# Gated bidirectional decayed averaging with a quantised GELU feed-forward and residual

A Trainium2 kernel in raw Bass, and a series of changes to it. Each change is traced through the code, then its result is given.

For each block `n` (a batch entry and one half of its sequence) the vector engine clips exponentials, runs forward and backward `tensor_tensor_scan`s over `EK` and `EKV`, gates, divides, and with the scalar engine writes `CT` tiles of `mix`; in the fast pass the feed-forward part of the block whose `mix` is ready is interleaved with this work. The tensor engine multiplies `mix` by `w1` into `h_ps`, the scalar engine quantises to `q16` and applies Gelu, whose result ends in `act`, and a second matmul fills `y_ps`, to which `result` adds the residual tile held in `xy`. The sync engine loads `V`, `R`, `VP`, weights and residual tiles and stores the sums, using two `xy` slots and two ring slots for each weight matrix. The weights are first cast to float16, and are compared with their originals during the fast pass; a flag computed at the end of the fast pass selects a float32 pass, `general_block`, on the engines that take part. Counting semaphores order every transfer between engines, and most waits name the tile, step or block count that must have been reached.

## The inputs

The reference program's inputs, by name, type and shape:

~~~text
x: float32 [4, 1024, 1024]
fside_BxSxS_0: float32 [4, 1024, 1024]
cond_512: float32 [4, 256]
L0_cond_w: float32 [1024]
L0_cond_u: float32 [1024]
L0_ffn_W1: float32 [4096, 1024]
L0_ffn_W2: float32 [1024, 4096]
~~~

## The kernel

This version passes the check below.

~~~python
from contextlib import ExitStack
import concourse.bass as bass
from concourse import mybir
P = 128
ALU = mybir.AluOpType
ACT = mybir.ActivationFunctionType
F16 = mybir.dt.float16
F32 = mybir.dt.float32
I16 = mybir.dt.int16
I32 = mybir.dt.int32
AX_X = mybir.AxisListType.X
CLIP = 30.0
EXP_CLIP = 10686474581524.463
DEN_MIN = 1e-8
QSTEP = 0.1
OUT_SCALE = 64.0
ACT_SCALE = 16.0
V_LIMIT = 1000.0
def adaln_ffn_kernel(nc, x, fside, cond, w, u, w1, w2, out):
    B, HALVES, CT, _, T = x.shape
    TD = cond.shape[1]
    STEPS = w1.shape[0]
    DT = w2.shape[0]
    FT = w2.shape[2]
    FPS = FT // STEPS
    BLOCKS = B * HALVES
    ITER = STEPS // 2
    CHUNK = FPS * CT * P
    PIECE = CHUNK // ITER
    assert DT == STEPS == CT and HALVES == 2 and FPS == 4 and CHUNK == FT * P
    with ExitStack() as ctx:
        def sb(name, shape, dt):
            return ctx.enter_context(nc.sbuf_tensor(name, shape, dt))
        def sem(name):
            return ctx.enter_context(nc.semaphore(name))
        w1_half = nc.dram_tensor("w1_half", [STEPS, P, CHUNK], F16).ap()
        w2_half = nc.dram_tensor("w2_half", [DT, P, CHUNK], F16).ap()
        w1_full = w1.rearrange("s p j c m -> s p (j c m)")
        w2_full = w2.rearrange("s p f m -> s p (f m)")
        w_ring = sb("w_ring", [P, 4, CHUNK], F16)
        act = sb("act", [P, FT, 2, T], F16)
        mix = sb("mix", [P, 2, CT, 2, T], F16)
        w1_ring = w_ring[:, 0:2, :].rearrange("p s (j c m) -> p s j c m", j=FPS, c=CT)
        w2_ring = w_ring[:, 2:4, :].rearrange("p s (f m) -> p s f m", f=FT)
        w_gen = w_ring[:, :, :].bitcast(F32).rearrange("p (s a) n -> p s (a n)", s=2)
        w1_gen = w_gen.rearrange("p s (j c m) -> p s j c m", j=FPS, c=CT)
        w2_gen = w_gen.rearrange("p s (f m) -> p s f m", f=FT)
        act_gen = act[:, :, :, :].bitcast(F32).rearrange("p f a t -> p f (a t)")
        mix_gen = mix[:, :, :, :, :].bitcast(F32).rearrange("p s c a t -> p s c (a t)")
        V = sb("V", [P, T], F32)
        R = sb("R", [P, T], F32)
        EK = sb("EK", [P, T], F32)
        BON = sb("BON", [P, T], F32)
        EKV = sb("EKV", [P, T], F32)
        NUM = sb("NUM", [P, T], F32)
        DEN = sb("DEN", [P, T], F32)
        VP = sb("VP", [P, T], F32)
        EKP = sb("EKP", [P, T], F32)
        EKVP = sb("EKVP", [P, T], F32)
        carry = sb("carry", [P, 2, CT], F32)
        q16 = sb("q16", [P, 2, T], I16)
        a32 = sb("a32", [P, 4, T], F32)
        xy = sb("xy", [P, 2, T], F32)
        chk_full = sb("chk_full", [P, PIECE], F32)
        chk_half = sb("chk_half", [P, PIECE], F16)
        w_sb = sb("w_sb", [P, CT], F32)
        u_sb = sb("u_sb", [P, CT], F32)
        cond_sb = sb("cond_sb", [P, B, TD], F32)
        tsum = sb("tsum", [P, B], F32)
        tf = sb("tf", [P, B], F32)
        dfac = sb("dfac", [P, B], F32)
        ogain = sb("ogain", [P, B], F32)
        ogain_gen = sb("ogain_gen", [P, B], F32)
        decay = sb("decay", [P, B, CT], F32)
        bad = sb("bad", [P, BLOCKS * 2 * ITER], F32)
        vsum = sb("vsum", [P, BLOCKS * CT], F32)
        verdict = sb("verdict", [P, 4], F32)
        ones = sb("ones", [P, 1], F32)
        flag = sb("flag", [1, 1], I32)
        h_ps = [ctx.enter_context(nc.psum_tensor(f"h_ps{j}", [P, T], F32)) for j in range(FPS)]
        y_ps = [ctx.enter_context(nc.psum_tensor(f"y_ps{j}", [P, T], F32)) for j in range(2)]
        f_ps = ctx.enter_context(nc.psum_tensor("f_ps", [P, 1], F32))
        s_const = sem("s_const")
        s_setup = sem("s_setup")
        s_w1cast = sem("s_w1cast")
        s_w2cast = sem("s_w2cast")
        s_v = sem("s_v")
        s_r = sem("s_r")
        s_vp = sem("s_vp")
        s_exps = sem("s_exps")
        s_expp = sem("s_expp")
        s_tanh = sem("s_tanh")
        s_ekp = sem("s_ekp")
        s_ekvp = sem("s_ekvp")
        s_denp = sem("s_denp")
        s_nump = sem("s_nump")
        s_ek = sem("s_ek")
        s_ekv = sem("s_ekv")
        s_bon = sem("s_bon")
        s_vchk = sem("s_vchk")
        s_vbon = sem("s_vbon")
        s_nfwd = sem("s_nfwd")
        s_dfwd = sem("s_dfwd")
        s_nbwd = sem("s_nbwd")
        s_dbwd = sem("s_dbwd")
        s_carry = sem("s_carry")
        s_num1 = sem("s_num1")
        s_den1 = sem("s_den1")
        s_num2 = sem("s_num2")
        s_den2 = sem("s_den2")
        s_den3 = sem("s_den3")
        s_rcp = sem("s_rcp")
        s_gate = sem("s_gate")
        s_out = sem("s_out")
        s_mixhi = sem("s_mixhi")
        s_mix = sem("s_mix")
        s_w1 = [sem(f"s_w1_{k}") for k in range(2)]
        s_w2 = [sem(f"s_w2_{k}") for k in range(2)]
        s_wgen = [sem(f"s_wgen_{k}") for k in range(2)]
        s_h = sem("s_h")
        s_q = [sem(f"s_q{j}") for j in range(FPS)]
        s_gelu = [sem(f"s_gelu{j}") for j in range(FPS)]
        s_ahi = [sem(f"s_ahi{j}") for j in range(FPS)]
        s_alo = [sem(f"s_alo{j}") for j in range(FPS)]
        s_y = sem("s_y")
        s_x = [sem(f"s_x{k}") for k in range(2)]
        s_res = [sem(f"s_res{k}") for k in range(2)]
        s_store = [sem(f"s_store{k}") for k in range(2)]
        s_chkload = sem("s_chkload")
        s_chk = sem("s_chk")
        s_vote = sem("s_vote")
        s_votes = sem("s_votes")
        s_flag = sem("s_flag")
        block = ctx.enter_context(nc.Block())
        def each_block(eng, do_block, first):
            with eng.Fori(0, B - 1) as b:
                do_block(first + 2 * b, b, b, 0)
                do_block(first + 2 * b + 1, b, b + 1, 1)
            do_block(first + BLOCKS - 2, B - 1, B - 1, 0)
            do_block(first + BLOCKS - 1, B - 1, None, 1)
        @block.sync
        def _(sp):
            sp.dma_start(w_sb[:], w).then_inc(s_const, 16)
            sp.dma_start(u_sb[:], u).then_inc(s_const, 16)
            sp.dma_start(cond_sb[:, :, :].rearrange("p b t -> p (b t)"),
                         cond.rearrange("(o b) t -> o (b t)", o=1).to_broadcast([P, B * TD])).then_inc(s_const, 16)
            def load_tile(g, pg, b, late, c):
                if late:
                    sp.wait_ge(s_ekvp, pg)
                    sp.dma_start(VP[:, :], fside[b, 0, c]).then_inc(s_vp, 16)
                v_from, r_from = fside[b, int(late), c], x[b, int(late), c]
                sp.wait_ge(s_gate, g)
                sp.dma_start(R[:, :], r_from).then_inc(s_r, 16)
                sp.dma_start(V[:, :], v_from).then_inc(s_v, 16)
            def load_check(n, phase, i):
                full, half = ((w1_full, w1_half), (w2_full, w2_half))[phase]
                sp.wait_ge(s_chk, 2 * ITER * n + ITER * phase + i)
                sp.dma_start(chk_full[:, :], full[n].rearrange("p (i m) -> i p m", i=ITER)[i]).then_inc(s_chkload, 16)
                sp.dma_start(chk_half[:, :], half[n].rearrange("p (i m) -> i p m", i=ITER)[i]).then_inc(s_chkload, 16)
            for c in range(CT):
                load_tile(c, c, 0, True, c)
            sp.wait_ge(s_w1cast, 16 * STEPS)
            for k in range(2):
                sp.dma_start(w_ring[:, k, :], w1_half[k]).then_inc(s_w1[k], 16)
            sp.wait_ge(s_w2cast, 16 * DT)
            for k in range(2):
                sp.dma_start(w_ring[:, 2 + k, :], w2_half[k]).then_inc(s_w2[k], 16)
            def residual(n, b, slot, i, k):
                sp.wait_ge(s_store[k], 16 * (ITER * n + i))
                sp.dma_start(xy[:, k, :], x[b, 1 - slot, 2 * i + k]).then_inc(s_x[k], 16)
            def store(n, b, slot, i, k):
                sp.wait_ge(s_res[k], ITER * n + i + 1)
                sp.dma_start(out[b, 1 - slot, 2 * i + k], xy[:, k, :]).then_inc(s_store[k], 16)
            def ffn_block(n, b, next_b, slot):
                for i in range(ITER):
                    if next_b is not None:
                        load_tile(CT * (n + 1) + i, CT * next_b + i, next_b, slot == 1, i)
                    if i == 0:
                        for k in range(2):
                            residual(n, b, slot, 0, k)
                    for k in range(2):
                        s = 2 * i + k
                        if not (next_b is None and i == ITER - 1):
                            sp.wait_ge(s_h, FT * n + FPS * (s + 1))
                            sp.dma_start(w_ring[:, k, :], w1_half[(s + 2) % STEPS]).then_inc(s_w1[k], 16)
                        if k == 0:
                            load_check(n, 0, i)
                for i in range(ITER):
                    if next_b is not None:
                        c = ITER + i
                        load_tile(CT * (n + 1) + c, CT * next_b + c, next_b, slot == 1, c)
                    for k in range(2):
                        d = 2 * i + k
                        if not (next_b is None and i == ITER - 1):
                            sp.wait_ge(s_y, DT * n + d + 1)
                            sp.dma_start(w_ring[:, 2 + k, :], w2_half[(d + 2) % DT]).then_inc(s_w2[k], 16)
                        if k == 0:
                            load_check(n, 1, i)
                        store(n, b, slot, i, k)
                        if i + 1 < ITER:
                            residual(n, b, slot, i + 1, k)
            each_block(sp, ffn_block, 0)
            for k in range(2):
                sp.wait_ge(s_store[k], 16 * ITER * BLOCKS)
            def general_block(n, b, next_b, slot):
                for c in range(CT):
                    load_tile(CT * n + c, CT * (B + b) + c, b, slot == 0, c)
                for k in range(2):
                    residual(n, b, slot, 0, k)
                for t in range(STEPS + DT):
                    k = t % 2
                    m = n - BLOCKS
                    if t < 2:
                        sp.wait_ge(s_y, DT * n)
                    elif t < STEPS + 2:
                        sp.wait_ge(s_h, FT * n + FPS * (t - 1))
                    else:
                        sp.wait_ge(s_y, DT * n + (t - STEPS - 1))
                    src = w1_full[t] if t < STEPS else w2_full[t - STEPS]
                    sp.dma_start(w_gen[:, k, :], src).then_inc(s_wgen[k], 16)
                    if t >= STEPS + 2:
                        d = t - STEPS - 2
                        store(n, b, slot, d // 2, k)
                        residual(n, b, slot, d // 2 + 1, k)
                for d in (DT - 2, DT - 1):
                    store(n, b, slot, d // 2, d % 2)
            sp.wait_ge(s_flag, 1)
            needs_general = sp.value_load(flag[0:1, 0:1], min_val=0, max_val=1)
            with sp.If(needs_general > 0):
                each_block(sp, general_block, BLOCKS)
                for k in range(2):
                    sp.wait_ge(s_store[k], 16 * ITER * 2 * BLOCKS)
        @block.gpsimd
        def _(pool):
            for c in range(STEPS):
                pool.dma_start(w1_half[c], w1_full[c]).then_inc(s_w1cast, 16)
            for d in range(DT):
                pool.dma_start(w2_half[d], w2_full[d]).then_inc(s_w2cast, 16)
            pool.wait_ge(s_w1cast, 16 * STEPS)
            pool.wait_ge(s_w2cast, 16 * DT)
        @block.tensor
        def _(pe):
            def hidden(n, i, weights, parts, loaded):
                pe.wait_ge(s_mix, CT * (n + 1))
                for k in range(2):
                    loaded(k)
                    for j in range(FPS):
                        pe.wait_ge(s_q[j], STEPS * n + 2 * i + k)
                        for c in range(CT):
                            for p, rhs in enumerate(parts(c)):
                                mm = pe.matmul(h_ps[j][:, :], weights[:, k, j, c, :], rhs,
                                               start=(c == 0 and p == 0),
                                               stop=(c == CT - 1 and p == len(parts(c)) - 1))
                        mm.then_inc(s_h, 1)
            def output(n, i, weights, parts, loaded, s_act):
                for k in range(2):
                    loaded(k)
                    pe.wait_ge(s_res[k], ITER * n + i)
                    for f in range(FT):
                        if k == 0:
                            pe.wait_ge(s_act[f % FPS], STEPS * n + f // FPS + 1)
                        for p, rhs in enumerate(parts(f)):
                            mm = pe.matmul(y_ps[k][:, :], weights[:, k, f, :], rhs,
                                           start=(f == 0 and p == 0),
                                           stop=(f == FT - 1 and p == len(parts(f)) - 1))
                    mm.then_inc(s_y, 1)
            def ffn_block(n, b, next_b, slot):
                with pe.Fori(0, ITER) as i:
                    hidden(n, i, w1_ring, lambda c: [mix[:, slot, c, p, :] for p in range(2)],
                           lambda k: pe.wait_ge(s_w1[k], 16 * (ITER * n + i + 1)))
                with pe.Fori(0, ITER) as i:
                    output(n, i, w2_ring, lambda f: [act[:, f, p, :] for p in range(2)],
                           lambda k: pe.wait_ge(s_w2[k], 16 * (ITER * n + i + 1)), s_alo)
            each_block(pe, ffn_block, 0)
            pe.wait_ge(s_vote, 5)
            pe.matmul(f_ps[0:1, 0:1], verdict[:, 3:4], ones[:, :], start=True, stop=True).then_inc(s_votes, 1)
            def general_block(n, b, next_b, slot):
                m = n - BLOCKS
                with pe.Fori(0, ITER) as i:
                    hidden(n, i, w1_gen, lambda c: [mix_gen[:, slot, c, :]],
                           lambda k: pe.wait_ge(s_wgen[k], 16 * (2 * ITER * m + i + 1)))
                with pe.Fori(0, ITER) as i:
                    output(n, i, w2_gen, lambda f: [act_gen[:, f, :]],
                           lambda k: pe.wait_ge(s_wgen[k], 16 * (2 * ITER * m + ITER + i + 1)), s_gelu)
            pe.wait_ge(s_flag, 1)
            needs_general = pe.value_load(flag[0:1, 0:1], min_val=0, max_val=1)
            with pe.If(needs_general > 0):
                each_block(pe, general_block, BLOCKS)
        @block.scalar
        def _(act_e):
            act_e.wait_ge(s_const, 48)
            nc.scalar.activation(w_sb[:, :], w_sb[:, :], ACT.Exp).then_inc(s_setup, 1)
            act_e.wait_ge(s_setup, 1)
            nc.scalar.activation(w_sb[:, :], w_sb[:, :], ACT.Exp, scale=-1.0).then_inc(s_setup, 1)
            act_e.wait_ge(s_setup, 3)
            nc.scalar.activation(tf[:, :], tsum[:, :], ACT.Tanh, scale=0.5).then_inc(s_setup, 1)
            def exps(g, pg, late, c):
                if late:
                    act_e.wait_ge(s_vp, 16 * (pg + 1))
                    act_e.wait_ge(s_dfwd, g)
                    nc.scalar.activation(EKP[:, :], VP[:, :], ACT.Exp).then_inc(s_expp, 1)
                act_e.wait_ge(s_v, 16 * (g + 1))
                act_e.wait_ge(s_den1, g)
                nc.scalar.activation(EK[:, :], V[:, :], ACT.Exp).then_inc(s_exps, 1)
                act_e.wait_ge(s_den2, g)
                nc.scalar.activation(BON[:, :], V[:, :], ACT.Exp, bias=u_sb[:, bass.ds(c, 1)]).then_inc(s_exps, 1)
            def tanh(g):
                act_e.wait_ge(s_r, 16 * (g + 1))
                nc.scalar.activation(R[:, :], R[:, :], ACT.Tanh, scale=0.5).then_inc(s_tanh, 1)
            def mix_hi(g, slot, c, used):
                act_e.wait_ge(s_out, g + 1)
                act_e.wait_ge(s_h, used)
                nc.scalar.activation(mix[:, slot, c, 0, :], NUM[:, :], ACT.Copy).then_inc(s_mixhi, 1)
            def quantise(n, i, p, scale):
                for t in (2 * p, 2 * p + 1):
                    j = t % FPS
                    act_e.wait_ge(s_h, FT * n + 2 * FPS * i + t + 1)
                    nc.scalar.activation(q16[:, t % 2, :], h_ps[j][:, :], ACT.Copy, scale=scale).then_inc(s_q[j], 1)
            def gelus(n, i, p):
                for t in (2 * p, 2 * p + 1):
                    j, s = t % FPS, STEPS * n + 2 * i + t // FPS
                    act_e.wait_ge(s_q[j], s + 1)
                    act_e.wait_ge(s_alo[j], s)
                    nc.scalar.activation(a32[:, j, :], q16[:, t % 2, :], ACT.Gelu_apprx_tanh, scale=QSTEP).then_inc(s_gelu[j], 1)
            def act_hi(n, i, p):
                for t in (2 * p, 2 * p + 1):
                    j, s = t % FPS, STEPS * n + 2 * i + t // FPS
                    act_e.wait_ge(s_gelu[j], s + 1)
                    nc.scalar.activation(act[:, 2 * FPS * i + t, 0, :], a32[:, j, :], ACT.Copy, scale=ACT_SCALE).then_inc(s_ahi[j], 1)
            with act_e.Fori(0, CT) as c:
                exps(c, c, True, c)
                tanh(c)
                mix_hi(c, 0, c, 0)
            def ffn_block(n, b, next_b, slot):
                late = slot == 1
                with act_e.Fori(0, ITER) as i:
                    g, pg = CT * (n + 1) + i, None if next_b is None else CT * next_b + i
                    for p in range(FPS):
                        quantise(n, i, p, 1.0 / QSTEP / OUT_SCALE)
                        gelus(n, i, p)
                        act_hi(n, i, p)
                        if p == 0 and next_b is not None:
                            exps(g, pg, late, i)
                        if p == 1 and next_b is not None:
                            tanh(g)
                    if next_b is not None:
                        mix_hi(g, 1 - slot, i, FT * n)
                if next_b is not None:
                    with act_e.Fori(0, ITER) as i:
                        g = CT * (n + 1) + ITER + i
                        exps(g, CT * next_b + ITER + i, late, ITER + i)
                        tanh(g)
                        mix_hi(g, 1 - slot, ITER + i, FT * n)
            each_block(act_e, ffn_block, 0)
            def general_block(n, b, next_b, slot):
                with act_e.Fori(0, CT) as c:
                    exps(CT * n + c, CT * (B + b) + c, slot == 0, c)
                    tanh(CT * n + c)
                with act_e.Fori(0, ITER) as i:
                    for p in range(FPS):
                        for t in (2 * p, 2 * p + 1):
                            j = (t - 2) % FPS
                            act_e.wait_ge(s_gelu[j], STEPS * n + 2 * i + ((t - 2) // FPS + 1 if t >= 2 else 0))
                        quantise(n, i, p, 1.0 / QSTEP)
                        for t in (2 * p, 2 * p + 1):
                            j, s = t % FPS, STEPS * n + 2 * i + t // FPS
                            act_e.wait_ge(s_q[j], s + 1)
                            nc.scalar.activation(act_gen[:, 2 * FPS * i + t, :], q16[:, t % 2, :],
                                                 ACT.Gelu_apprx_tanh, scale=QSTEP).then_inc(s_gelu[j], 1)
            act_e.wait_ge(s_flag, 1)
            needs_general = act_e.value_load(flag[0:1, 0:1], min_val=0, max_val=1)
            with act_e.If(needs_general > 0):
                each_block(act_e, general_block, BLOCKS)
        @block.vector
        def _(dve):
            v = nc.vector
            v.memset(ones[:, :], 1.0)
            dve.wait_ge(s_const, 48)
            dve.wait_ge(s_setup, 2)
            v.reduce_sum(tsum[:, :], cond_sb[:, :, :], AX_X).then_inc(s_setup, 1)
            dve.wait_ge(s_setup, 4)
            v.tensor_scalar(tf[:, :], tf[:, :], 0.5, 0.5, ALU.mult, ALU.add).then_inc(s_setup, 1)
            dve.wait_ge(s_setup, 5)
            v.tensor_scalar(dfac[:, :], tf[:, :], 0.5, 0.5, ALU.mult, ALU.add).then_inc(s_setup, 1)
            v.tensor_scalar(ogain_gen[:, :], tf[:, :], 0.2, 0.8, ALU.mult, ALU.add).then_inc(s_setup, 1)
            dve.wait_ge(s_setup, 7)
            v.tensor_scalar(ogain_gen[:, :], ogain_gen[:, :], 0.5, None, ALU.mult).then_inc(s_setup, 1)
            dve.wait_ge(s_setup, 8)
            v.tensor_scalar(ogain[:, :], ogain_gen[:, :], OUT_SCALE, None, ALU.mult).then_inc(s_setup, 1)
            for b in range(B):
                v.tensor_scalar(decay[:, b, :], w_sb[:, :], dfac[:, b:b + 1], None, ALU.mult).then_inc(s_setup, 1)
            dve.wait_ge(s_setup, 9 + B)
            def dec(b, c):
                return decay[:, b, bass.ds(c, 1)].to_broadcast([P, T])
            def prefix(g, pg, b, c):
                dve.wait_ge(s_expp, pg + 1)
                dve.wait_ge(s_dfwd, g)
                v.tensor_scalar(EKP[:, :], EKP[:, :], EXP_CLIP, None, ALU.min).then_inc(s_ekp, 1)
                dve.wait_ge(s_ekp, pg + 1)
                v.tensor_tensor(EKVP[:, :], EKP[:, :], VP[:, :], ALU.mult).then_inc(s_ekvp, 1)
                dve.wait_ge(s_ekvp, pg + 1)
                v.tensor_tensor_scan(EKP[:, :], dec(b, c), EKP[:, :], 0.0, ALU.mult, ALU.add).then_inc(s_denp, 1)
                v.tensor_tensor_scan(EKVP[:, :], dec(b, c), EKVP[:, :], 0.0, ALU.mult, ALU.add).then_inc(s_nump, 1)
            def weigh(g):
                dve.wait_ge(s_exps, 2 * g + 1)
                dve.wait_ge(s_mix, g)
                v.tensor_scalar(EK[:, :], EK[:, :], EXP_CLIP, None, ALU.min).then_inc(s_ek, 1)
                v.scalar_tensor_tensor(out=EKV[:, :], in0=V[:, :], scalar=1.0, in1=V[:, :], op0=ALU.mult, op1=ALU.mult,
                                       accum_out=vsum[:, bass.ds(g, 1)]).then_inc(s_vchk, 1)
                dve.wait_ge(s_ek, g + 1)
                dve.wait_ge(s_vchk, g + 1)
                v.tensor_tensor(EKV[:, :], EK[:, :], V[:, :], ALU.mult).then_inc(s_ekv, 1)
                dve.wait_ge(s_exps, 2 * g + 2)
                v.scalar_tensor_tensor(out=BON[:, :], in0=BON[:, :], scalar=EXP_CLIP, in1=EK[:, :],
                                       op0=ALU.min, op1=ALU.subtract).then_inc(s_bon, 1)
            def forward(g, pg, late, b, c):
                n0 = EKVP[:, T - 1:T] if late else 0.0
                d0 = EKP[:, T - 1:T] if late else 0.0
                if late:
                    dve.wait_ge(s_denp, pg + 1)
                    dve.wait_ge(s_nump, pg + 1)
                dve.wait_ge(s_ekv, g + 1)
                v.tensor_tensor_scan(NUM[:, :], dec(b, c), EKV[:, :], n0, ALU.mult, ALU.add).then_inc(s_nfwd, 1)
                v.tensor_tensor_scan(DEN[:, :], dec(b, c), EK[:, :], d0, ALU.mult, ALU.add).then_inc(s_dfwd, 1)
                dve.wait_ge(s_bon, g + 1)
                v.tensor_tensor(V[:, :], BON[:, :], V[:, :], ALU.mult).then_inc(s_vbon, 1)
            def backward(g, late, b, c):
                n0 = 0.0 if late else carry[:, 0, bass.ds(c, 1)]
                d0 = 0.0 if late else carry[:, 1, bass.ds(c, 1)]
                dve.wait_ge(s_nfwd, g + 1)
                v.tensor_tensor_scan(EKV[:, ::-1], dec(b, c), EKV[:, ::-1], n0, ALU.mult, ALU.add).then_inc(s_nbwd, 1)
                dve.wait_ge(s_dfwd, g + 1)
                v.tensor_tensor_scan(EK[:, ::-1], dec(b, c), EK[:, ::-1], d0, ALU.mult, ALU.add).then_inc(s_dbwd, 1)
            def keep_carry(g, c):
                v.tensor_copy(carry[:, 0, bass.ds(c, 1)], EKV[:, 0:1]).then_inc(s_carry, 1)
                v.tensor_copy(carry[:, 1, bass.ds(c, 1)], EK[:, 0:1]).then_inc(s_carry, 1)
            def sums(g, late, c):
                dve.wait_ge(s_nfwd, g + 1)
                dve.wait_ge(s_nbwd, g + 1)
                v.tensor_tensor(NUM[:, :], NUM[:, :], EKV[:, :], ALU.add).then_inc(s_num1, 1)
                dve.wait_ge(s_dfwd, g + 1)
                dve.wait_ge(s_dbwd, g + 1)
                if late:
                    keep_carry(g, c)
                v.tensor_tensor(DEN[:, :], DEN[:, :], EK[:, :], ALU.add).then_inc(s_den1, 1)
                dve.wait_ge(s_num1, g + 1)
                dve.wait_ge(s_vbon, g + 1)
                v.tensor_tensor(NUM[:, :], NUM[:, :], V[:, :], ALU.add).then_inc(s_num2, 1)
                dve.wait_ge(s_den1, g + 1)
                v.tensor_tensor(DEN[:, :], DEN[:, :], BON[:, :], ALU.add).then_inc(s_den2, 1)
                dve.wait_ge(s_den2, g + 1)
                v.tensor_scalar(DEN[:, :], DEN[:, :], DEN_MIN, None, ALU.max).then_inc(s_den3, 1)
                dve.wait_ge(s_num2, g + 1)
                dve.wait_ge(s_tanh, g + 1)
                v.scalar_tensor_tensor(out=NUM[:, :], in0=R[:, :], scalar=1.0, in1=NUM[:, :],
                                       op0=ALU.add, op1=ALU.mult).then_inc(s_gate, 1)
            def divide(g, b, gain, dst):
                dve.wait_ge(s_den3, g + 1)
                v.reciprocal(DEN[:, :], DEN[:, :]).then_inc(s_rcp, 1)
                dve.wait_ge(s_gate, g + 1)
                dve.wait_ge(s_rcp, g + 1)
                return v.scalar_tensor_tensor(out=dst, in0=NUM[:, :], scalar=gain[:, bass.ds(b, 1)],
                                              in1=DEN[:, :], op0=ALU.mult, op1=ALU.mult)
            def mix_lo(g, slot, c):
                dve.wait_ge(s_mixhi, g + 1)
                v.tensor_tensor(mix[:, slot, c, 1, :], NUM[:, :], mix[:, slot, c, 0, :],
                                ALU.subtract).then_inc(s_mix, 1)
            def tile_part(part, g, pg, late, b, c, slot):
                if part == 0:
                    if late:
                        prefix(g, pg, b, c)
                    weigh(g)
                if part == 1:
                    forward(g, pg, late, b, c)
                    backward(g, late, b, c)
                if part == 2:
                    sums(g, late, c)
                if part == 3:
                    divide(g, b, ogain, NUM[:, :]).then_inc(s_out, 1)
                    mix_lo(g, slot, c)
            def act_lo(n, i, p):
                for t in (2 * p, 2 * p + 1):
                    j, s = t % FPS, STEPS * n + 2 * i + t // FPS
                    dve.wait_ge(s_ahi[j], s + 1)
                    v.scalar_tensor_tensor(out=act[:, 2 * FPS * i + t, 1, :], in0=a32[:, j, :], scalar=ACT_SCALE,
                                           in1=act[:, 2 * FPS * i + t, 0, :], op0=ALU.mult,
                                           op1=ALU.subtract).then_inc(s_alo[j], 1)
            def result(n, i, k, scale):
                dve.wait_ge(s_y, DT * n + 2 * i + k + 1)
                dve.wait_ge(s_x[k], 16 * (ITER * n + i + 1))
                v.scalar_tensor_tensor(out=xy[:, k, :], in0=y_ps[k][:, :], scalar=scale, in1=xy[:, k, :],
                                       op0=ALU.mult, op1=ALU.add).then_inc(s_res[k], 1)
            def check(n, phase, i):
                at = 2 * ITER * n + ITER * phase + i
                dve.wait_ge(s_chkload, 32 * (at + 1))
                v.scalar_tensor_tensor(out=chk_half[:, :], in0=chk_full[:, :], scalar=1.0, in1=chk_half[:, :],
                                       op0=ALU.mult, op1=ALU.not_equal,
                                       accum_out=bad[:, bass.ds(at, 1)]).then_inc(s_chk, 1)
            with dve.Fori(0, CT) as c:
                for part in range(4):
                    tile_part(part, c, c, True, 0, c, 0)
            def ffn_block(n, b, next_b, slot):
                late = slot == 1
                with dve.Fori(0, ITER) as i:
                    for p in range(FPS):
                        act_lo(n, i, p)
                        if next_b is not None:
                            tile_part(p, CT * (n + 1) + i, CT * next_b + i, late, next_b, i, 1 - slot)
                    check(n, 0, i)
                with dve.Fori(0, ITER) as i:
                    for p in range(FPS):
                        if next_b is not None:
                            c = ITER + i
                            tile_part(p, CT * (n + 1) + c, CT * next_b + c, late, next_b, c, 1 - slot)
                        if p % 2 == 1:
                            result(n, i, p // 2, 1.0 / ACT_SCALE)
                    check(n, 1, i)
            each_block(dve, ffn_block, 0)
            dve.wait_ge(s_chk, 2 * ITER * BLOCKS)
            dve.wait_ge(s_vchk, BLOCKS * CT)
            v.reduce_sum(verdict[:, 0:1], bad[:, :], AX_X).then_inc(s_vote, 1)
            v.reduce_max(verdict[:, 1:2], vsum[:, :], AX_X).then_inc(s_vote, 1)
            dve.wait_ge(s_vote, 2)
            v.tensor_scalar(verdict[:, 2:3], verdict[:, 1:2], V_LIMIT ** 2, None, ALU.is_gt).then_inc(s_vote, 1)
            dve.wait_ge(s_vote, 3)
            v.tensor_tensor(verdict[:, 3:4], verdict[:, 0:1], verdict[:, 2:3], ALU.add).then_inc(s_vote, 1)
            dve.wait_ge(s_vote, 4)
            v.tensor_scalar(verdict[:, 3:4], verdict[:, 3:4], 1.0, None, ALU.min).then_inc(s_vote, 1)
            dve.wait_ge(s_votes, 1)
            v.tensor_scalar(flag[:, :], f_ps[0:1, 0:1], 1.0, None, ALU.min).then_inc(s_flag, 1)
            def general_block(n, b, next_b, slot):
                with dve.Fori(0, CT) as c:
                    g, pg, late = CT * n + c, CT * (B + b) + c, slot == 0
                    if late:
                        prefix(g, pg, b, c)
                    dve.wait_ge(s_exps, 2 * g + 1)
                    v.tensor_scalar(EK[:, :], EK[:, :], EXP_CLIP, None, ALU.min).then_inc(s_ek, 1)
                    dve.wait_ge(s_ek, g + 1)
                    v.tensor_tensor(EKV[:, :], EK[:, :], V[:, :], ALU.mult).then_inc(s_ekv, 1)
                    dve.wait_ge(s_exps, 2 * g + 2)
                    v.scalar_tensor_tensor(out=BON[:, :], in0=BON[:, :], scalar=EXP_CLIP, in1=EK[:, :],
                                           op0=ALU.min, op1=ALU.subtract).then_inc(s_bon, 1)
                    forward(g, pg, late, b, c)
                    backward(g, late, b, c)
                    sums(g, late, c)
                    divide(g, b, ogain_gen, mix_gen[:, slot, c, :]).then_inc(s_mix, 1)
                with dve.Fori(0, ITER) as i:
                    for k in range(2):
                        result(n, i, k, 1.0)
            dve.wait_ge(s_flag, 1)
            needs_general = dve.value_load(flag[0:1, 0:1], min_val=0, max_val=1)
            with dve.If(needs_general > 0):
                each_block(dve, general_block, BLOCKS)
def kernel(**inputs):
    import numpy as _np
    import concourse.bacc as _bacc
    from concourse import mybir as _mybir
    from concourse.bass_utils import run_bass_kernel_spmd as _run
    x, fside = _np.asarray(inputs["x"]), _np.asarray(inputs["fside_BxSxS_0"])
    w1, w2 = _np.asarray(inputs["L0_ffn_W1"]), _np.asarray(inputs["L0_ffn_W2"])
    B, S, C = x.shape
    F = w1.shape[0]
    CT, FT, T = C // 128, F // 128, S // 2
    def tiles(a):
        return a.reshape(B, 2, T, CT, 128).transpose(0, 1, 3, 4, 2)
    laid = {
        "x": tiles(x),
        "fside": tiles(fside),
        "cond": _np.asarray(inputs["cond_512"]),
        "w": _np.asarray(inputs["L0_cond_w"]).reshape(CT, 128).T,
        "u": _np.asarray(inputs["L0_cond_u"]).reshape(CT, 128).T,
        "w1": w1.reshape(FT // 4, 4, 128, CT, 128).transpose(0, 4, 1, 3, 2),
        "w2": w2.reshape(CT, 128, FT, 128).transpose(0, 3, 2, 1),
    }
    nc = _bacc.Bacc("TRN2", target_bir_lowering=False, num_devices=1)
    arrays, args = {}, []
    for name, a in laid.items():
        a = _np.ascontiguousarray(a)
        arrays[f"in_{name}_dram"] = a
        args.append(nc.dram_tensor(f"in_{name}_dram", a.shape, _mybir.dt.from_np(a.dtype), kind="ExternalInput").ap())
    out = nc.dram_tensor("out_0_dram", (B, 2, CT, 128, T), _mybir.dt.float32, kind="ExternalOutput").ap()
    adaln_ffn_kernel(nc, *args, out)
    r = _run(nc, [arrays], core_ids=[0])
    return r.results[0]["out_0_dram"].transpose(0, 1, 4, 2, 3).reshape(B, S, C)
~~~

## The check

Each version is built for the chip and then run in the instruction-level simulator with its race detector on. The run must end, and the outputs must be finite and agree with the reference within bounds. A version can fail by a data race (a PSUM bank conflict among them), a semaphore race, a deadlock, NaN or inf, wrong values, a read of memory that it has not written, or a refusal by the build. The simulator fills memory that was never written with NaN and refuses most reads of bytes that still belong to an earlier tile.

## Change 1, to the kernel above

~~~diff
--- before.py
+++ after.py
@@ -15,6 +15,7 @@
 QSTEP = 0.1
 OUT_SCALE = 64.0
 ACT_SCALE = 16.0
+FREE = 1
 V_LIMIT = 1000.0
 def adaln_ffn_kernel(nc, x, fside, cond, w, u, w1, w2, out):
     B, HALVES, CT, _, T = x.shape
@@ -131,6 +132,9 @@
         s_vote = sem("s_vote")
         s_votes = sem("s_votes")
         s_flag = sem("s_flag")
+        def begin_free(eng, sems):
+            for x in sems:
+                eng.sem_inc(x, FREE)
         block = ctx.enter_context(nc.Block())
         def each_block(eng, do_block, first):
             with eng.Fori(0, B - 1) as b:
@@ -140,6 +144,7 @@
             do_block(first + BLOCKS - 1, B - 1, None, 1)
         @block.sync
         def _(sp):
+            begin_free(sp, s_store)
             sp.dma_start(w_sb[:], w).then_inc(s_const, 16)
             sp.dma_start(u_sb[:], u).then_inc(s_const, 16)
             sp.dma_start(cond_sb[:, :, :].rearrange("p b t -> p (b t)"),
@@ -297,30 +302,30 @@
             def exps(g, pg, late, c):
                 if late:
                     act_e.wait_ge(s_vp, 16 * (pg + 1))
-                    act_e.wait_ge(s_dfwd, g)
+                    act_e.wait_ge(s_dfwd, FREE + g)
                     nc.scalar.activation(EKP[:, :], VP[:, :], ACT.Exp).then_inc(s_expp, 1)
                 act_e.wait_ge(s_v, 16 * (g + 1))
-                act_e.wait_ge(s_den1, g)
+                act_e.wait_ge(s_den1, FREE + g)
                 nc.scalar.activation(EK[:, :], V[:, :], ACT.Exp).then_inc(s_exps, 1)
-                act_e.wait_ge(s_den2, g)
+                act_e.wait_ge(s_den2, FREE + g)
                 nc.scalar.activation(BON[:, :], V[:, :], ACT.Exp, bias=u_sb[:, bass.ds(c, 1)]).then_inc(s_exps, 1)
             def tanh(g):
                 act_e.wait_ge(s_r, 16 * (g + 1))
                 nc.scalar.activation(R[:, :], R[:, :], ACT.Tanh, scale=0.5).then_inc(s_tanh, 1)
             def mix_hi(g, slot, c, used):
                 act_e.wait_ge(s_out, g + 1)
-                act_e.wait_ge(s_h, used)
+                act_e.wait_ge(s_h, FREE + used)
                 nc.scalar.activation(mix[:, slot, c, 0, :], NUM[:, :], ACT.Copy).then_inc(s_mixhi, 1)
             def quantise(n, i, p, scale):
                 for t in (2 * p, 2 * p + 1):
                     j = t % FPS
-                    act_e.wait_ge(s_h, FT * n + 2 * FPS * i + t + 1)
+                    act_e.wait_ge(s_h, FREE + FT * n + 2 * FPS * i + t + 1)
                     nc.scalar.activation(q16[:, t % 2, :], h_ps[j][:, :], ACT.Copy, scale=scale).then_inc(s_q[j], 1)
             def gelus(n, i, p):
                 for t in (2 * p, 2 * p + 1):
                     j, s = t % FPS, STEPS * n + 2 * i + t // FPS
-                    act_e.wait_ge(s_q[j], s + 1)
-                    act_e.wait_ge(s_alo[j], s)
+                    act_e.wait_ge(s_q[j], FREE + s + 1)
+                    act_e.wait_ge(s_alo[j], FREE + s)
                     nc.scalar.activation(a32[:, j, :], q16[:, t % 2, :], ACT.Gelu_apprx_tanh, scale=QSTEP).then_inc(s_gelu[j], 1)
             def act_hi(n, i, p):
                 for t in (2 * p, 2 * p + 1):
~~~

The change defines `FREE = 1`, has the sync engine add it to both `s_store` semaphores through `begin_free`, and raises by `FREE` several of the scalar engine's waits in `exps`, `mix_hi`, `quantise` and `gelus`. Two things are to be checked: whether `s_store[k]` reaches the counts that `residual` waits for only once the stores have landed, and whether every semaphore awaited with `FREE` can reach its raised count.

`begin_free(sp, s_store)` puts 1 into both `s_store` semaphores before any store, while `sp.wait_ge(s_store[k], 16 * (ITER * n + i))` carries no `FREE`. A wait for 16 therefore passes on 15 of the store's 16 increments, and `residual` may load into `xy[:, k, :]` while one engine's share of the store is outstanding. This fault first arises at `i = 1` of block 0, after a first store.

The raised waits are on `s_dfwd`, `s_den1`, `s_den2`, `s_h`, `s_q` and `s_alo`. None of these is passed to `begin_free`; each starts at 0 and is raised only by its compute instructions. For tile 0 the scalar engine meets `act_e.wait_ge(s_dfwd, FREE + g)`, a wait for 1, ahead of the `EKP` exponential. The one instruction that adds to `s_dfwd` is the `DEN` scan in `forward`, behind `prefix` on the vector engine.

`prefix(0, 0, ...)` begins with `dve.wait_ge(s_expp, pg + 1)`, a wait for 1, and only that `EKP` exponential raises `s_expp`. Each engine waits for the other at 0. Sync stops at tile 1 on `s_ekvp`, so no store is ever issued.

Verdict: it deadlocks.

Result: the version deadlocked.

~~~text
DeadlockException: Deadlock detected!
simulate(): machine quiescent with 6 timeline(s) still parked — deadlock:
  Core 0: DVE waits for ACT, ACT waits for DVE.
  The program has branches, so an instruction said to be still to come may never run.
  Core 0: DVE is stuck at I-5497 (EventSemaphore, just before kernel.py:403): s_expp (Sem108) is 0 and must be >= 1. ACT I-3852 (Activation, kernel.py:306) would add 1, but ACT is stuck at it; 4 more instructions would add to it.
  Core 0: ACT is stuck at I-3852 (Activation, kernel.py:306): s_dfwd (Sem120) is 0 and must be >= 1. DVE I-5529 (TensorScalarPtr, kernel.py:429) would add 1, but comes 17 instructions after I-5497, where DVE is stuck; 10 more instructions would add to it.
[cut]
~~~

## Change 2, to the kernel above

~~~diff
--- before.py
+++ after.py
@@ -172,12 +172,11 @@
                 sp.wait_ge(s_res[k], ITER * n + i + 1)
                 sp.dma_start(out[b, 1 - slot, 2 * i + k], xy[:, k, :]).then_inc(s_store[k], 16)
             def ffn_block(n, b, next_b, slot):
+                for k in range(2):
+                    residual(n, b, slot, 0, k)
                 for i in range(ITER):
                     if next_b is not None:
                         load_tile(CT * (n + 1) + i, CT * next_b + i, next_b, slot == 1, i)
-                    if i == 0:
-                        for k in range(2):
-                            residual(n, b, slot, 0, k)
                     for k in range(2):
                         s = 2 * i + k
                         if not (next_b is None and i == ITER - 1):
@@ -358,9 +357,6 @@
                     tanh(CT * n + c)
                 with act_e.Fori(0, ITER) as i:
                     for p in range(FPS):
-                        for t in (2 * p, 2 * p + 1):
-                            j = (t - 2) % FPS
-                            act_e.wait_ge(s_gelu[j], STEPS * n + 2 * i + ((t - 2) // FPS + 1 if t >= 2 else 0))
                         quantise(n, i, p, 1.0 / QSTEP)
                         for t in (2 * p, 2 * p + 1):
                             j, s = t % FPS, STEPS * n + 2 * i + t // FPS
~~~

The change issues the first two `residual` loads of `ffn_block` ahead of its first `load_tile`, and drops the `s_gelu` waits before `quantise` in the scalar engine's `general_block`. Two things are to be checked: whether the `s_store` waits in the moved `residual` calls can be met at that point of the sync queue, and whether each `quantise` overwrites a `q16` half only after its earlier Gelu has read it.

With `i = 0` the moved calls wait for `s_store[k]` at `16 * ITER * n`. Block `n - 1` issues `ITER` stores per `k`, each adding 16, all earlier on the sync queue, and each `store` passed its `s_res` wait before its DMA was issued. The count therefore arrives without anything later on that queue; for block 0 it is 0. A block still makes `ITER` loads per `k`, one in flight at a time, so `result` counts the right tile at `16 * (ITER * n + i + 1)`.

In `general_block` the scalar engine's order is quantise `2p`, quantise `2p + 1`, Gelu `2p`, Gelu `2p + 1`, then the next `p`. Quantise `t` stands behind Gelu `t - 2`, the previous reader of `q16[:, t % 2, :]`, with one activation between them. The Trainium skill's page "PSUM — Partial Sum Buffer" states that the ScalarE queue is strict FIFO, which alone does not show that the Gelu has read the half before the quantise writes it; but `general_block` stands under `If(needs_general > 0)`, so with these inputs the pair likely never runs. The read after write is kept by `act_e.wait_ge(s_q[j], s + 1)`.

Verdict: it passes the check.

Result: the version passed the check.

## Change 3, on top of change 2

~~~diff
--- before.py
+++ after.py
@@ -394,12 +394,11 @@
                 v.tensor_scalar(EKP[:, :], EKP[:, :], EXP_CLIP, None, ALU.min).then_inc(s_ekp, 1)
                 dve.wait_ge(s_ekp, pg + 1)
                 v.tensor_tensor(EKVP[:, :], EKP[:, :], VP[:, :], ALU.mult).then_inc(s_ekvp, 1)
+                v.tensor_tensor_scan(EKP[:, :], dec(b, c), EKP[:, :], 0.0, ALU.mult, ALU.add).then_inc(s_denp, 1)
                 dve.wait_ge(s_ekvp, pg + 1)
-                v.tensor_tensor_scan(EKP[:, :], dec(b, c), EKP[:, :], 0.0, ALU.mult, ALU.add).then_inc(s_denp, 1)
                 v.tensor_tensor_scan(EKVP[:, :], dec(b, c), EKVP[:, :], 0.0, ALU.mult, ALU.add).then_inc(s_nump, 1)
             def weigh(g):
                 dve.wait_ge(s_exps, 2 * g + 1)
-                dve.wait_ge(s_mix, g)
                 v.tensor_scalar(EK[:, :], EK[:, :], EXP_CLIP, None, ALU.min).then_inc(s_ek, 1)
                 v.scalar_tensor_tensor(out=EKV[:, :], in0=V[:, :], scalar=1.0, in1=V[:, :], op0=ALU.mult, op1=ALU.mult,
                                        accum_out=vsum[:, bass.ds(g, 1)]).then_inc(s_vchk, 1)
~~~

The change moves the `EKP` scan in `prefix` ahead of the wait on `s_ekvp`, and removes the wait on `s_mix` from `weigh`. Two things are to be checked: whether the product into `EKVP` has read `EKP` before the in-place scan overwrites it, and whether all readers of the previous tile's `EK`, `EKV` and `NUM` are done before the next tile writes them.

In `prefix` the product `v.tensor_tensor(EKVP[:, :], EKP[:, :], VP[:, :], ALU.mult)` reads `EKP`, and the scan directly behind it overwrites `EKP`. Both run on the vector engine, whose queue the Trainium skill's page "TensorE: Matmul & The Clock Gate" calls strict FIFO. The product's elements likely stream in before the scan's, so each is likely read before the scan writes, though the queue order alone does not prove it. The scan's own input is the clipped `EKP`, covered by `dve.wait_ge(s_ekp, pg + 1)`. The `EKVP` scan, which reads the product, still stands behind `dve.wait_ge(s_ekvp, pg + 1)`.

For tile `g`, the scalar engine writes `EK` only after `s_den1` reaches `g`, when the previous `DEN` addition has read it; `weigh` then waits for `s_exps` at `2 * g + 1`. The last readers of the previous `EKV` are `keep_carry` and the `NUM` addition, vector instructions ahead of `weigh`, and `sums` has waited for them: for the `NUM` addition on `s_num1`, and for `keep_carry` on `s_den1`, which the `DEN` addition behind it raises.

The previous `NUM` is read by `mix_hi` and `mix_lo`. The vector engine passed `s_mixhi` at `g` before `mix_lo`, and `forward` writes `NUM` only after `s_ekv` at `g + 1`, raised by an instruction behind `mix_lo`.

Verdict: it passes the check.

Result: the version passed the check.

## Change 4, to the kernel above

~~~diff
--- before.py
+++ after.py
@@ -358,9 +358,6 @@
                     tanh(CT * n + c)
                 with act_e.Fori(0, ITER) as i:
                     for p in range(FPS):
-                        for t in (2 * p, 2 * p + 1):
-                            j = (t - 2) % FPS
-                            act_e.wait_ge(s_gelu[j], STEPS * n + 2 * i + ((t - 2) // FPS + 1 if t >= 2 else 0))
                         quantise(n, i, p, 1.0 / QSTEP)
                         for t in (2 * p, 2 * p + 1):
                             j, s = t % FPS, STEPS * n + 2 * i + t // FPS
~~~

The change removes the waits on `s_gelu` that stood before each `quantise` in the scalar engine's `general_block`. Two things are to be checked: whether each `quantise` writes `q16[:, t % 2, :]` only after the Gelu of tile `t - 2` has read it, and whether the same order holds for the first pair of each loop turn, whose earlier readers belong to the preceding turn or block.

For each `p` the scalar engine issues quantise `2p`, quantise `2p + 1`, Gelu `2p`, Gelu `2p + 1`. Tile `t` uses half `t % 2`, so quantise 2 overwrites what Gelu 0 reads, with Gelu 1 between them, and quantise 3 follows Gelu 1 with quantise 2 between. The Trainium skill's page "TensorE: Matmul & The Clock Gate" gives ScalarE a strict FIFO queue. That queue order alone does not show that the half has been read when it is overwritten; but `general_block` stands under `If(needs_general > 0)`, so with these inputs the pair likely never runs. The opposite hazard, Gelu reading a fresh half, keeps `act_e.wait_ge(s_q[j], s + 1)`.

In a turn with `i > 0`, quantise 0 and 1 follow Gelu 6 and 7 of the preceding turn on the same queue. At a later general block the `exps` and `tanh` instructions of `CT` tiles also stand between. Before the first general block the last readers are in `gelus`, and `act_hi` has waited for them with `act_e.wait_ge(s_gelu[j], s + 1)`. The removed lines were waits only, so the counts in `s_gelu` that `output` awaits are unchanged.

Verdict: it passes the check.

Result: the version passed the check.

## Change 5, on top of change 2

~~~diff
--- before.py
+++ after.py
@@ -240,7 +240,6 @@
         @block.tensor
         def _(pe):
             def hidden(n, i, weights, parts, loaded):
-                pe.wait_ge(s_mix, CT * (n + 1))
                 for k in range(2):
                     loaded(k)
                     for j in range(FPS):
@@ -264,6 +263,7 @@
                                            stop=(f == FT - 1 and p == len(parts(f)) - 1))
                     mm.then_inc(s_y, 1)
             def ffn_block(n, b, next_b, slot):
+                pe.wait_ge(s_mix, CT * (n + 1))
                 with pe.Fori(0, ITER) as i:
                     hidden(n, i, w1_ring, lambda c: [mix[:, slot, c, p, :] for p in range(2)],
                            lambda k: pe.wait_ge(s_w1[k], 16 * (ITER * n + i + 1)))
@@ -274,6 +274,7 @@
             pe.wait_ge(s_vote, 5)
             pe.matmul(f_ps[0:1, 0:1], verdict[:, 3:4], ones[:, :], start=True, stop=True).then_inc(s_votes, 1)
             def general_block(n, b, next_b, slot):
+                pe.wait_ge(s_mix, CT * (n + 1))
                 m = n - BLOCKS
                 with pe.Fori(0, ITER) as i:
                     hidden(n, i, w1_gen, lambda c: [mix_gen[:, slot, c, :]],
@@ -335,6 +336,8 @@
                 with act_e.Fori(0, ITER) as i:
                     g, pg = CT * (n + 1) + i, None if next_b is None else CT * next_b + i
                     for p in range(FPS):
+                        if p == 0 and next_b is not None:
+                            exps(g, pg, late, i)
                         quantise(n, i, p, 1.0 / QSTEP / OUT_SCALE)
                         gelus(n, i, p)
                         act_hi(n, i, p)
~~~

The change moves the tensor engine's `s_mix` wait from `hidden` to the start of each block function, and adds an `exps` call before `quantise` at `p == 0` in the scalar engine's `ffn_block`. Two things are to be checked: whether one `s_mix` wait per block covers every `mix` read in `hidden`, and whether `s_exps` and `s_expp` advance by the amounts that `weigh` and `prefix` count per tile.

`pe.wait_ge(s_mix, CT * (n + 1))` contains no loop index, and `hidden` runs `ITER` times per block with one `n`. `s_mix` only rises, by 1 per finished tile, and the wait stands ahead of the loop on the same engine, so one wait covers every `mix` read of the block.

At `p == 0` there are now two `exps` calls for one tile, before `quantise` and after `act_hi`. They add 4 to `s_exps`, where `weigh` counts 2 per tile. In block 0 at `i = 0`, `g` is `CT`; the first call brings `s_exps` to `2 * CT + 2`. After `act_lo`, the vector engine passes `dve.wait_ge(s_exps, 2 * g + 1)` on that count and clips `EK` in place.

The second call's `EK` exponential waits for `s_v` and for `s_den1` at `CT`, both met by then. It stands behind the `act_hi` that `act_lo` awaited, so no wait orders it against the clip's read of `EK`: a data race. Where `late` holds, `s_expp` also runs a count ahead of `prefix`, but only in later blocks.

Verdict: it fails with a data race.

Result: the version failed with a data race.

~~~text
RaceCondition: Single-core race (core 0)
READ(EK) without proper synchronization with prior op WRITE(EK) which is Activation instruction #52, but this READ is only synchronized with Activation instructions through #51.
Prior Instruction I-3924 : ACT Activation wait:S[s_den1]>=R[Activation_tmp_3861] out=[dt.float32@EK_set:[[512, 128], [1, 512]]] in=[dt.float32@V_set:[[512, 128], [1, 512]], 0, 1, 0] func=ActivationFunctionType.Exp  update:S[s_exps]++1
[cut]
~~~

## Change 6, on top of change 2

~~~diff
--- before.py
+++ after.py
@@ -172,8 +172,6 @@
                 sp.wait_ge(s_res[k], ITER * n + i + 1)
                 sp.dma_start(out[b, 1 - slot, 2 * i + k], xy[:, k, :]).then_inc(s_store[k], 16)
             def ffn_block(n, b, next_b, slot):
-                for k in range(2):
-                    residual(n, b, slot, 0, k)
                 for i in range(ITER):
                     if next_b is not None:
                         load_tile(CT * (n + 1) + i, CT * next_b + i, next_b, slot == 1, i)
~~~

The change removes from `ffn_block` on the sync engine the two `residual` calls for `i = 0` that stood ahead of its loop. Two things are to be checked: whether `s_x[k]` reaches the count that `result` waits for in every turn, and whether `xy[:, k, :]` holds the matching tile of `x` each time `result` adds it and `store` writes it out.

Only `residual` adds to `s_x[k]`. In `ffn_block` the calls left are `residual(n, b, slot, i + 1, k)`, each directly behind `store(n, b, slot, i, k)` on the sync queue. In block 0 with `i = 0` and `k = 0`, that store begins with `sp.wait_ge(s_res[k], ITER * n + i + 1)`, a wait for 1. `s_res[0]` is raised only by `result`, and `result(0, 0, 0, ...)` needs `dve.wait_ge(s_x[k], 16 * (ITER * n + i + 1))`, a wait for 16. `s_x[0]` is 0, because its first load is queued behind the store.

So sync waits for the vector engine to raise `s_res[0]`, and the vector engine waits for sync to load `xy[:, 0, :]`. The tensor engine joins them in its next `output` turn, at `pe.wait_ge(s_res[k], ITER * n + i)` for 1.

For the contents, no remaining call of `ffn_block` loads tiles 0 and 1 of `x` into `xy`, so `xy` could not hold the matching tile in the first turn. The wait on `s_x[0]` stops the vector engine before that read.

Verdict: it deadlocks.

Result: the version deadlocked.

~~~text
DeadlockException: Deadlock detected!
simulate(): machine quiescent with 6 timeline(s) still parked — deadlock:
  Core 0: SP waits for DVE, DVE waits for SP.
  The program has branches, so an instruction said to be still to come may never run.
  Core 0: SP is stuck at I-7442 (FusedRegOps, just before kernel.py:173): s_res0 (Sem160) is 0 and must be >= 1. DVE I-5857 (TensorScalarPtr, kernel.py:485) would add 1, but DVE is stuck at it; 7 more instructions would add to it.
  Core 0: DVE is stuck at I-5857 (TensorScalarPtr, kernel.py:485): s_x0 (Sem158) is 0 and must be >= 16. SP I-257 (DMACopy, kernel.py:170) would add 16, but comes 4 instructions after I-7442, where SP is stuck; 27 more instructions would add to it.
[cut]
~~~
